# Feed-forward SiLU on the scalar engine issued over two groups at a time, with a four-slot g_full

A Trainium2 kernel in raw Bass, reviewed for correctness before it was run.

## The reference

~~~python
import numpy as np
import jax
import jax.numpy as jnp
def _softmax(x, axis=-1):
    return jax.nn.softmax(x, axis=axis)
def _gelu(x):
    return jax.nn.gelu(x, approximate=True)
def _silu(x):
    return jax.nn.silu(x)
def _sigmoid(x):
    return jax.nn.sigmoid(x)
def _layernorm(x, axis=-1, eps=1e-05):
    m = jnp.mean(x, axis=axis, keepdims=True)
    v = jnp.var(x, axis=axis, keepdims=True)
    return (x - m) / jnp.sqrt(v + eps)
def _scatter_add(tgt, idx, src, axis=0):
    return tgt.at[idx].add(src)
def _segment_sum(src, seg, n):
    return jax.ops.segment_sum(src, seg, n)
kernel_name = 'mk_macaron_d1_jaxref_r4_1f1334'
def setup_inputs(seed: int=0):
    np.random.seed(seed)
    _w = jnp.asarray
    def _L0_attn_setup():
        import jax, jax.numpy as jnp
        import numpy as np
        B, T, D, N = (8, 512, 256, 64)
        key = jax.random.key(seed)
        ks = jax.random.split(key, 6)
        sD = 1.0 / np.sqrt(D)
        sN = 1.0 / np.sqrt(N)
        return {'x': jax.random.normal(ks[0], (B, T, D), dtype=jnp.float32), 'Wa': jax.random.normal(ks[1], (D, N), dtype=jnp.float32) * sD, 'ba': jnp.zeros((N,), jnp.float32), 'Wb': jax.random.normal(ks[2], (D, N), dtype=jnp.float32) * sD, 'bb': jnp.zeros((N,), jnp.float32), 'Wc': jax.random.normal(ks[3], (D, N), dtype=jnp.float32) * sD, 'bc': jnp.zeros((N,), jnp.float32), 'Wd': jax.random.normal(ks[4], (D, D), dtype=jnp.float32) * sD, 'bd': jnp.zeros((D,), jnp.float32), 'Wy': jax.random.normal(ks[5], (N, D), dtype=jnp.float32) * sN, 'by': jnp.zeros((D,), jnp.float32)}
    _L0_attn_in = _L0_attn_setup()
    def _L0_ffn_setup():
        import jax, jax.numpy as jnp
        import numpy as np
        B, S, H, F, G = (8, 512, 256, 1024, 128)
        EPS = 1e-05
        def _dequant(q, scales, g):
            K, N = q.shape
            w = (q.astype(jnp.float32) - 128.0).reshape(K // g, g, N) * scales[:, None, :]
            return w.reshape(K, N)
        key = jax.random.key(seed)
        ks = jax.random.split(key, 8)
        x = jax.random.normal(ks[0], (B, S, H), dtype=jnp.float32)
        ln_gamma = jnp.ones((H,), jnp.float32)
        ln_beta = jnp.zeros((H,), jnp.float32)
        fc1_q = jax.random.randint(ks[1], (H, F), 0, 64, dtype=jnp.int32)
        fc2_q = jax.random.randint(ks[2], (F, H), 0, 64, dtype=jnp.int32)
        fc1_scales = jax.random.uniform(ks[3], (H // G, F), jnp.float32) * 0.02 + 0.001
        fc2_scales = jax.random.uniform(ks[4], (F // G, H), jnp.float32) * 0.02 + 0.001
        fc1_bias = jax.random.normal(ks[5], (F,), jnp.float32) * 0.02
        fc2_bias = jax.random.normal(ks[6], (H,), jnp.float32) * 0.02
        return {'x': x, 'ln_gamma': ln_gamma, 'ln_beta': ln_beta, 'fc1_q': fc1_q, 'fc1_scales': fc1_scales, 'fc1_bias': fc1_bias, 'fc2_q': fc2_q, 'fc2_scales': fc2_scales, 'fc2_bias': fc2_bias}
    _L0_ffn_in = _L0_ffn_setup()
    _d = {'L0_attn_x': _L0_attn_in['x'], 'L0_attn_Wa': _L0_attn_in['Wa'], 'L0_attn_ba': _L0_attn_in['ba'], 'L0_attn_Wb': _L0_attn_in['Wb'], 'L0_attn_bb': _L0_attn_in['bb'], 'L0_attn_Wc': _L0_attn_in['Wc'], 'L0_attn_bc': _L0_attn_in['bc'], 'L0_attn_Wd': _L0_attn_in['Wd'], 'L0_attn_bd': _L0_attn_in['bd'], 'L0_attn_Wy': _L0_attn_in['Wy'], 'L0_attn_by': _L0_attn_in['by'], 'L0_ffn_ln_gamma': _L0_ffn_in['ln_gamma'], 'L0_ffn_ln_beta': _L0_ffn_in['ln_beta'], 'L0_ffn_fc1_q': _L0_ffn_in['fc1_q'], 'L0_ffn_fc1_scales': _L0_ffn_in['fc1_scales'], 'L0_ffn_fc1_bias': _L0_ffn_in['fc1_bias'], 'L0_ffn_fc2_q': _L0_ffn_in['fc2_q'], 'L0_ffn_fc2_scales': _L0_ffn_in['fc2_scales'], 'L0_ffn_fc2_bias': _L0_ffn_in['fc2_bias']}
    _x0 = _d['L0_attn_x']
    _d['L0_attn_x'] = jax.random.normal(jax.random.fold_in(jax.random.key(seed), 1), (8, 1024, 256), dtype=_x0.dtype)
    del _x0
    return _d
def reference(L0_attn_x, L0_attn_Wa, L0_attn_ba, L0_attn_Wb, L0_attn_bb, L0_attn_Wc, L0_attn_bc, L0_attn_Wd, L0_attn_bd, L0_attn_Wy, L0_attn_by, L0_ffn_ln_gamma, L0_ffn_ln_beta, L0_ffn_fc1_q, L0_ffn_fc1_scales, L0_ffn_fc1_bias, L0_ffn_fc2_q, L0_ffn_fc2_scales, L0_ffn_fc2_bias):
    def _L0_attn_ref(x, Wa, ba, Wb, bb, Wc, bc, Wd, bd, Wy, by):
        import jax, jax.numpy as jnp
        import numpy as np
        B, T, D, N = (8, 512, 256, 64)
        a = jax.nn.sigmoid(jnp.einsum('btd,dn->btn', x, Wa) + ba)
        b = jnp.einsum('btd,dn->btn', x, Wb) + bb
        c = jnp.tanh(jnp.einsum('btd,dn->btn', x, Wc) + bc)
        d = jnp.einsum('btd,de->bte', x, Wd) + bd
        def step(s, abc):
            at, bt, ct = abc
            s = at * s + (1.0 - at) * bt
            return (s, ct * s)
        aT = jnp.swapaxes(a, 0, 1)
        bT = jnp.swapaxes(b, 0, 1)
        cT = jnp.swapaxes(c, 0, 1)
        s0 = jnp.zeros((x.shape[0], Wa.shape[1]), x.dtype)
        _, csT = jax.lax.scan(step, s0, (aT, bT, cT))
        cs = jnp.swapaxes(csT, 0, 1)
        y = jnp.einsum('btn,nd->btd', cs, Wy) + by + d
        return y
    def _L0_ffn_ref(x, ln_gamma, ln_beta, fc1_q, fc1_scales, fc1_bias, fc2_q, fc2_scales, fc2_bias):
        import jax, jax.numpy as jnp
        import numpy as np
        B, S, H, F, G = (8, 512, 256, 1024, 128)
        EPS = 1e-05
        def _dequant(q, scales, g):
            K, N = q.shape
            w = (q.astype(jnp.float32) - 128.0).reshape(K // g, g, N) * scales[:, None, :]
            return w.reshape(K, N)
        residual = x
        mu = jnp.mean(x, axis=-1, keepdims=True)
        var = jnp.mean(jnp.square(x - mu), axis=-1, keepdims=True)
        h = (x - mu) * jax.lax.rsqrt(var + EPS) * ln_gamma + ln_beta
        hf = h.reshape(-1, H)
        w1 = _dequant(fc1_q, fc1_scales, G)
        y = hf @ w1 + fc1_bias
        y = jax.nn.silu(y)
        w2 = _dequant(fc2_q, fc2_scales, G)
        z = y @ w2 + fc2_bias
        return residual + 0.5 * z.reshape(residual.shape)
    x = L0_attn_x
    x = x + 0.5 * _L0_ffn_ref(_layernorm(x, axis=-1), L0_ffn_ln_gamma, L0_ffn_ln_beta, L0_ffn_fc1_q, L0_ffn_fc1_scales, L0_ffn_fc1_bias, L0_ffn_fc2_q, L0_ffn_fc2_scales, L0_ffn_fc2_bias)
    x = x + _L0_attn_ref(_layernorm(x, axis=-1), L0_attn_Wa, L0_attn_ba, L0_attn_Wb, L0_attn_bb, L0_attn_Wc, L0_attn_bc, L0_attn_Wd, L0_attn_bd, L0_attn_Wy, L0_attn_by)
    x = x + 0.5 * _L0_ffn_ref(_layernorm(x, axis=-1), L0_ffn_ln_gamma, L0_ffn_ln_beta, L0_ffn_fc1_q, L0_ffn_fc1_scales, L0_ffn_fc1_bias, L0_ffn_fc2_q, L0_ffn_fc2_scales, L0_ffn_fc2_bias)
    return x
_drawn_inputs = setup_inputs
def setup_inputs(seed=0):
    import zlib
    import numpy as np
    out = dict(_drawn_inputs(seed))
    spreads = {'L0_attn_ba': (0.0, 2.0),
     'L0_attn_bb': (0.0, 2.0),
     'L0_attn_bc': (0.0, 2.0),
     'L0_attn_bd': (0.0, 2.0),
     'L0_attn_by': (0.0, 2.0),
     'L0_ffn_ln_gamma': (1.0, 0.2),
     'L0_ffn_ln_beta': (0.0, 0.1)}
    factors = {'L0_attn_Wa': 8.0,
     'L0_attn_Wb': 8.0,
     'L0_attn_Wc': 8.0,
     'L0_attn_Wd': 61.685,
     'L0_attn_Wy': 8.0,
     'L0_ffn_fc1_bias': 60.275,
     'L0_ffn_fc2_bias': 200.0}
    for name, (base, spread) in spreads.items():
        noise = np.random.default_rng([zlib.crc32(name.encode()), seed]).standard_normal(out[name].shape)
        drawn = base * np.exp(spread * noise) if base else spread * noise
        out[name] = jnp.asarray(drawn.astype(out[name].dtype))
    for name, factor in factors.items():
        out[name] = (out[name] * factor).astype(out[name].dtype)
    return out
~~~

## The kernel before

This version passed the check below.

Parts that the change does not touch are left out, as marked.

~~~python
from contextlib import ExitStack
import concourse.bass as bass
from concourse import mybir
ALU = mybir.AluOpType
ACT = mybir.ActivationFunctionType
AX = mybir.AxisListType
F32 = mybir.dt.float32
F32R = mybir.dt.float32r
I32 = mybir.dt.int32
P = 128
TILE = 512
SUB = TILE // P
LAG = 4
WIDE = 4096.0
EPS = 1e-5
ZERO_POINT = 128.0
def macaron_kernel(nc, x, wa, ba, wb, bb, wc, bc, wd, bd, wy, by, gamma, beta,
                   q1, s1, b1, q2, s2, b2, out):
    B, S, D = x.shape
    N = wa.shape[1]
    F = q1.shape[1]
    NT = B * S // TILE
    KC = D // P
    FC = F // P
    PAIRS = (NT - 4) // 2
    NATIVE = 2
    SPLIT = FC - NATIVE
    SUMS = SPLIT + 1
    BANKS = (((1, 1, 2, 1, 0, 2, 1, 0), (0, 0, 0, 2, 1, 0, 2, 1)),
             ((2, 2, 1, 2, 0, 1, 2, 0), (0, 0, 0, 1, 2, 0, 1, 2)))
    RESIDUAL_AT = (1, 2)
    STATISTICS_AT = 4
    RSQRT_AT = 6
    NORMALISE_AT = 7
    TURN_AT = (1, 3)
    TURN_OUT_AT = (1, 2, 3, 4)
    LOWER_PART_AT = (3, 5)
    TURN_BACK_AT = (5, 7)
    ADD_AT = (5, 7)
    assert KC == 2 and 2 * N == P and S == 2 * TILE and FC == 8 and NT % 2 == 0
    assert s1.shape[0] == KC and s2.shape[0] == FC
    x_view = x.rearrange("b s d -> (b s) d").rearrange("(t a p) d -> p t a d", p=P, a=SUB)
    out_view = out.rearrange("b s d -> (b s) d").rearrange("(t a p) d -> p t a d", p=P, a=SUB)
    R_S1, R_B1 = 0, KC * FC
    R_S2 = R_B1 + FC
    R_B2 = R_S2 + FC * KC
    R_GAMMA = R_B2 + KC
    R_BETA = R_GAMMA + KC
    R_AB = R_BETA + KC
    R_C = R_AB + 1
    ROWS = R_C + 1
    with ExitStack() as ctx:
        def sb(name, shape, dt=F32):
            return ctx.enter_context(nc.sbuf_tensor(name, shape, dt))
        def sem(name):
            return ctx.enter_context(nc.semaphore(name))
        resid = sb("resid", [P, NT, SUB, D])
        q1_int = sb("q1_int", [P, KC, F], I32)
        q2_int = sb("q2_int", [P, FC, D], I32)
        q1_sb = sb("q1_sb", [P, KC, F], F32R)
        q1_low = sb("q1_low", [P, KC, F], F32R)
        q2_sb = sb("q2_sb", [P, SPLIT, D], F32R)
        q2_low = sb("q2_low", [P, SPLIT, D], F32R)
        w2_full = sb("w2_full", [P, NATIVE, D])
        largest = sb("largest", [P, 4])
        wide_flag = sb("wide_flag", [1, 1], I32)
        wab_sb = sb("wab_sb", [P, KC, 2 * N])
        wd_sb = sb("wd_sb", [P, KC, D])
        wc_parts = sb("wc_parts", [P, KC, 2, N], F32R)
        wy_hi = sb("wy_hi", [P, D], F32R)
        wy_lo = sb("wy_lo", [P, D], F32R)
        bias_parts = sb("bias_parts", [N, 2, D], F32R)
        ones = sb("ones", [N, P], F32R)
        rows = sb("rows", [ROWS, P])
        cols = sb("cols", [P, ROWS])
        ident = sb("ident", [P, P])
        minus_half = sb("minus_half", [P, 2, SUB])
        stats = sb("stats", [P, SUB, 6])
        mean_var = sb("mean_var", [P, SUB, 2])
        neg_mean = sb("neg_mean", [P, SUB])
        var_terms = sb("var_terms", [P, 2, SUB])
        rstd = sb("rstd", [P, 2, SUB])
        shift = sb("shift", [P, 2, SUB])
        res_scale = sb("res_scale", [P, SUB])
        wait_holder = sb("wait_holder", [P, 1])
        silu_table = sb("silu_table", [P, 1])
        xhat = sb("xhat", [P, SUB, D])
        h_full = sb("h_full", [P, KC, TILE])
        h_hi = sb("h_hi", [P, 2, KC, TILE], F32R)
        h_lo = sb("h_lo", [P, 2, KC, TILE], F32R)
        u_sb = sb("u_sb", [P, 2, TILE])
        y_sb = sb("y_sb", [P, 4, TILE])
        g_full = sb("g_full", [P, 2, TILE])
        g_native = sb("g_native", [P, NATIVE, TILE])
        g_hi = sb("g_hi", [P, 4, TILE], F32R)
        g_lo = sb("g_lo", [P, 4, TILE], F32R)
        z_acc = sb("z_acc", [P, 2, KC, TILE])
        s2_wide = z_acc[:, 0, :, :].rearrange("p k n -> p (k n)")[:, 0:NATIVE * D].rearrange(
            "p (g d) -> p g d", g=NATIVE)
        assert FC * D == 2 * KC * TILE
        xn = q2_int[:, :, :].bitcast(F32).rearrange("p g d -> p (g d)")\
            .rearrange("p (b k n) -> p b k n", b=2, k=KC)
        xn_hi, xn_lo = h_hi, h_lo
        a_sb, b_sb, c_sb = u_sb[0:N, :, :], y_sb[0:N, 0:2, :], g_full[0:N, :, :]
        drive, state = y_sb[0:N, 2:4, :], z_acc[0:N, 0, :, :]
        scratch = q1_int[:, :, :].bitcast(F32).rearrange("p k f -> p (k f)").rearrange("p (b n) -> p b n", n=TILE)
        c_part, c_sum, cs_full = (scratch[0:N, i, :] for i in range(3))
        cs_parts = sb("cs_parts", [P, 2, TILE], F32R)
        raw = resid[:, NT - 1, :, :].rearrange("p a d -> p (a d)")
        bias_raw = raw[0:N, 0:2 * D].rearrange("p (b d) -> p b d", b=2)
        wy_raw = raw[:, 2 * D:3 * D]
        wc_raw = raw[:, 3 * D:3 * D + KC * N].rearrange("p (k n) -> p k n", k=KC)
        ps_fc1 = ctx.enter_context(nc.psum_tensor("ps_fc1", [P, 2, KC, TILE], F32))
        ps_z = ctx.enter_context(nc.psum_tensor("ps_z", [P, 3, TILE], F32))
        ps_tr = ctx.enter_context(nc.psum_tensor("ps_tr", [P, TILE], F32))
        ps_tr2 = ps_z[:, 2, :]
        back_banks = (ps_tr[:, :], ps_fc1[:, 0, 0, :])
        ps_ab = ps_z[:, 0, :]
        ps_c = ps_z[:, 1, :]
        ps_mix = ps_fc1
        x_loaded = [sem("x_loaded_even"), sem("x_loaded_odd")]
        rows_zero = sem("rows_zero")
        rows_loaded = sem("rows_loaded")
        mixer_rows_loaded = sem("mixer_rows_loaded")
        q1_loaded = sem("q1_loaded")
        q2_loaded = sem("q2_loaded")
        mixer_loaded = sem("mixer_loaded")
        ident_zero = sem("ident_zero")
        consts_ready = sem("consts_ready")
        rows_turned = sem("rows_turned")
        cols_ready = sem("cols_ready")
        q1_ready = sem("q1_ready")
        q2_ready = sem("q2_ready")
        s2_loaded = sem("s2_loaded")
        w2_int_ready = sem("w2_int_ready")
        w2_ready = sem("w2_ready")
        largest_found = sem("largest_found")
        largest_turned = sem("largest_turned")
        flag_ready = sem("flag_ready")
        wide_full = sem("wide_full")
        wide_ready = sem("wide_ready")
        raw_zero = sem("raw_zero")
        mixer_rounded = sem("mixer_rounded")
        mixer_ready = sem("mixer_ready")
        stored = sem("stored")
        stats_done = sem("stats_done")
        aggr_done = sem("aggr_done")
        terms_ready = sem("terms_ready")
        rstd_ready = sem("rstd_ready")
        shift_ready = sem("shift_ready")
        xhat_ready = sem("xhat_ready")
        resid_scaled = sem("resid_scaled")
# ... lines 153 to 157 left out
        u_ready = sem("u_ready")
        y_ready = sem("y_ready")
        g_hi_ready = sem("g_hi_ready")
        g_ready = sem("g_ready")
        fc2_done = sem("fc2_done")
        z_added = [sem(f"z{n}_added") for n in range(KC)]
        back_done = sem("back_done")
# ... lines 165 to 180 left out
        def col(r):
            return cols[:, r:r + 1]
        def wait(eng, signal, count):
            if type(count) is not int or count > 0:
                eng.wait_ge(signal, count)
        def native(g):
            return g < NATIVE
        def added_after(g):
            return max(g - NATIVE + 2, 1)
        def split_count(ff, g):
            return SPLIT * ff + (g - NATIVE)
        def split_slot(g, par):
            return (g - NATIVE + SPLIT * par) % 4
        def slot_free(step, g):
            return 2 * step - (6 if g - 4 >= NATIVE else 2 * (FC - SPLIT) + 6)
        def bank_of(g, n, par):
            return ps_z[:, BANKS[par][n][g], :]
# ... lines 198 to 218 left out
        def _(sp):
# ... lines 220 to 255 left out
            sp.wait_ge(stored, 16 * NT)
        @block.gpsimd
        def _(pool):
            nc.gpsimd.memset(rows[:, :], 0.0).then_inc(rows_zero, 1)
            nc.gpsimd.memset(ident[:, :], 0.0).then_inc(ident_zero, 1)
            pool.wait_ge(ident_zero, 1)
            nc.gpsimd.affine_select(out=ident[:, :], in_=ident[:, :], compare_op=ALU.not_equal, fill=1.0,
                                    base=0, pattern=[[-1, P]], channel_multiplier=1).then_inc(consts_ready, 1)
            pool.wait_ge(consts_ready, 1)
            nc.gpsimd.memset(minus_half[:, :, :], -0.5).then_inc(consts_ready, 1)
            pool.wait_ge(consts_ready, 2)
            nc.gpsimd.memset(bias_raw, 0.0).then_inc(raw_zero, 1)
            for v, r, at in ((ba, R_AB, 0), (bb, R_AB, N), (bc, R_C, N)):
                pool.dma_start(rows[r:r + 1, at:at + N],
                               v.rearrange("(a n) -> a n", a=1)).then_inc(mixer_rows_loaded, 16)
            def rsqrt(ln, twice):
                pool.wait_ge(aggr_done, ln + 1)
                wait(pool, xhat_ready, ln)
                n = 2 if twice else 1
                if twice:
                    nc.gpsimd.tensor_scalar(var_terms[:, 0, :], mean_var[:, :, 1], 1.0 + EPS, EPS * EPS,
                                            ALU.mult, ALU.add)
                    nc.gpsimd.tensor_scalar(var_terms[:, 1, :], mean_var[:, :, 1], 4.0, 4.0 * EPS,
                                            ALU.mult, ALU.add)
                else:
                    nc.gpsimd.tensor_scalar(var_terms[:, 0, :], mean_var[:, :, 1], 1.0, EPS, ALU.mult, ALU.add)
                nc.gpsimd.tensor_scalar(neg_mean[:, :], mean_var[:, :, 0], -1.0, 0.0, ALU.mult,
                                        ALU.add).then_inc(terms_ready, 1)
                pool.wait_ge(terms_ready, ln + 1)
                nc.gpsimd.tensor_tensor(rstd[:, 0:n, :], var_terms[:, 0:n, :], minus_half[:, 0:n, :],
                                        ALU.pow).then_inc(rstd_ready, 1)
                pool.wait_ge(rstd_ready, ln + 1)
                if twice:
                    nc.gpsimd.tensor_scalar(res_scale[:, :], rstd[:, 1, :], 1.0, 1.0, ALU.mult, ALU.add)
                means = neg_mean[:, :].rearrange("p (o a) -> p o a", o=1).broadcast_to([P, n, SUB])
                nc.gpsimd.tensor_tensor(shift[:, 0:n, :], rstd[:, 0:n, :], means, ALU.mult).then_inc(shift_ready, 1)
            def normalise(ln, t, blocks=range(SUB)):
                if blocks[0] == 0:
                    pool.wait_ge(shift_ready, ln + 1)
                    wait(pool, turned, 2 * ln)
                for a in blocks:
                    last = nc.gpsimd.tensor_scalar(xhat[:, a, :], resid[:, t, a, :], rstd[:, 0, a:a + 1],
                                                   shift[:, 0, a:a + 1], ALU.mult, ALU.add)
                if blocks[-1] == SUB - 1:
                    last.then_inc(xhat_ready, 1)
            def residual(ln, t, blocks=range(SUB)):
                if blocks[0] == 0:
                    pool.wait_ge(xhat_ready, ln + 1)
                for a in blocks:
                    last = nc.gpsimd.tensor_scalar(resid[:, t, a, :], resid[:, t, a, :], res_scale[:, a:a + 1],
                                                   shift[:, 1, a:a + 1], ALU.mult, ALU.add)
                if blocks[-1] == SUB - 1:
                    last.then_inc(resid_scaled, 1)
            def h_low(ln, ff, par, c):
                pool.wait_ge(h_hi_ready, 2 * ff + (c + 1))
                wait(pool, fc1_done, FC * ff - FC)
                nc.gpsimd.tensor_tensor(h_lo[:, par, c, :], h_full[:, c, :], h_hi[:, par, c, :].bitcast(F32),
                                        ALU.subtract).then_inc(h_ready, 1)
            def g_low(ff, g, par):
                if native(g):
                    return
                step, slot = FC * ff + g, split_slot(g, par)
                pool.wait_ge(g_hi_ready, step + 1)
                wait(pool, fc2_done, slot_free(step, g))
                nc.gpsimd.tensor_tensor(g_lo[:, slot, :], g_full[:, g % 2, :], g_hi[:, slot, :].bitcast(F32),
                                        ALU.subtract).then_inc(g_ready, 1)
            def xn_low(t, par, c):
                pool.wait_ge(turned_out, 2 * t + (2 * NT + c + 1))
                nc.gpsimd.tensor_tensor(xn_lo[:, par, c, :], xn[:, par, c, :], xn_hi[:, par, c, :].bitcast(F32),
                                        ALU.subtract).then_inc(xn_ready, 1)
            def cs_low(t, par):
                pool.wait_ge(cs_hi_ready, t + 1)
                if t == NT - 2:
                    pool.wait_ge(resid_scaled, NT + 1)
                elif t == NT - 1:
                    pool.wait_ge(h_ready, 2 * NT + 2)
                else:
                    pool.wait_ge(xn_ready, 2 * t + 4)
                nc.gpsimd.tensor_tensor(cs_parts[N:2 * N, par, :], cs_full, cs_parts[0:N, par, :].bitcast(F32),
                                        ALU.subtract).then_inc(cs_lo_ready, 1)
                pool.wait_ge(cs_lo_ready, t + 1)
            def feed_forward(ff0, ln0):
                def tile(t, par, before, behind):
                    ff, ln = t + ff0, t + ln0
                    for f in range(FC):
                        if f >= 1:
                            g_low(ff, f - 1, par)
                        elif before:
                            g_low(ff - 1, FC - 1, 1 - par)
                        if f in LOWER_PART_AT:
                            if behind >= 1:
                                h_low(ln + 1, ff + 1, 1 - par, LOWER_PART_AT.index(f))
                            elif ff0 == 0:
                                xn_low(0, 0, LOWER_PART_AT.index(f))
                        if behind >= 2 or ff0 == 0:
                            t2, twice = (t + 2, True) if behind >= 2 else (1 - behind, False)
                            if f == RSQRT_AT:
                                rsqrt(ln + 2, twice)
                            if f == NORMALISE_AT:
                                normalise(ln + 2, t2)
                        if behind >= 1 and f in RESIDUAL_AT:
                            residual(ln + 1, t + 1, halves[RESIDUAL_AT.index(f)])
                if ff0 == 0:
                    rsqrt(ln0, True)
                    normalise(ln0, 0)
                    residual(ln0, 0)
                    for c in range(KC):
                        h_low(ln0, ff0, 0, c)
                    rsqrt(ln0 + 1, True)
                    normalise(ln0 + 1, 1)
                    pool.wait_ge(s2_loaded, 16)
                    pool.wait_ge(w2_int_ready, 1)
                    nc.gpsimd.tensor_tensor(w2_full[:, :, :], w2_full[:, :, :], s2_wide,
                                            ALU.mult).then_inc(w2_ready, 1)
                each_tile(tile)
# ... lines 371 to 374 left out
                    cs_low(t - 1, 1 - par)
                twice = behind < 2
                rsqrt(t + (NT + 2), twice)
                for c in range(KC):
                    if behind:
                        xn_low(t + 1, 1 - par, c)
                    else:
                        h_low(2 * NT, NT, 0, c)
                if behind == 1:
                    residual(t + (NT + 2), 0)
            each_tile(mixer_tile)
            cs_low(NT - 1, 1)
            feed_forward(NT, 2 * NT)
        @block.scalar
        def _(act):
            act.dma_start(q1_int[:, :, :], q1.rearrange("(k p) f -> p k f", p=P)).then_inc(q1_loaded, 16)
            act.dma_start(q2_int[:, :, :], q2.rearrange("(g p) d -> p g d", p=P)).then_inc(q2_loaded, 16)
            act.wait_ge(consts_ready, 2)
            nc.scalar.activation(silu_table[:, :], minus_half[:, 0, 0:1], ACT.Silu)
            act.wait_ge(q1_loaded, 16)
            nc.scalar.activation(q1_sb[:, :, :], q1_int[:, :, :], ACT.Copy, bias=-ZERO_POINT).then_inc(q1_ready, 1)
            act.wait_ge(rows_turned, 1)
            nc.scalar.activation(cols[:, :], ps_tr2[:, 0:ROWS], ACT.Copy).then_inc(cols_ready, 1)
            act.wait_ge(q2_loaded, 16)
            nc.scalar.activation(q2_sb[:, :, :], q2_int[:, NATIVE:FC, :], ACT.Copy,
                                 bias=-ZERO_POINT).then_inc(q2_ready, 1)
            act.wait_ge(cols_ready, 1)
            def affine(ln, ff, par, c, outs=(0, 1), bank=ps_tr):
                if 0 in outs:
                    act.wait_ge(turned, 2 * ln + (c + 1))
                    wait(act, h_ready, 2 * ff + (c - 1))
                    nc.scalar.activation(h_full[:, c, :], bank[:, :], ACT.Identity, bias=col(R_BETA + c),
                                         scale=col(R_GAMMA + c)).then_inc(turned_out, 1)
                if 1 in outs:
                    act.wait_ge(turned_out, 2 * ln + (c + 1))
                    wait(act, fc1_done, FC * ff - FC)
                    nc.scalar.activation(h_hi[:, par, c, :], h_full[:, c, :], ACT.Copy).then_inc(h_hi_ready, 1)
            def first_group(step, f):
                act.wait_ge(fc1_done, step + 1)
                wait(act, y_ready, step - 1)
                nc.scalar.activation(u_sb[:, f % 2, :], ps_fc1[:, f % 2, 0, :], ACT.Identity,
                                     bias=col(R_B1 + f), scale=col(R_S1 + f)).then_inc(u_ready, 1)
            def first_sum(ff, par):
                for n in range(KC):
                    act.wait_ge(fc2_done, 2 * (FC * ff + (NATIVE - 1)) + (n + 1))
                    wait(act, back_done, 2 * ff - 2)
                    nc.scalar.activation(z_acc[:, par, n, :], bank_of(NATIVE - 1, n, par), ACT.Identity,
                                         bias=col(R_B2 + n)).then_inc(z_added[n], 1)
            def silu(ff, g, par):
                step = FC * ff + g
                act.wait_ge(y_ready, step + 1)
                if native(g):
                    wait(act, fc2_done, 2 * step - 14)
                    nc.scalar.activation(g_native[:, g, :], y_sb[:, g % 4, :], ACT.Silu).then_inc(g_hi_ready, 1)
                    return
                wait(act, g_ready, split_count(ff, g) - 1)
                nc.scalar.activation(g_full[:, g % 2, :], y_sb[:, g % 4, :], ACT.Silu)
                wait(act, fc2_done, slot_free(step, g))
                nc.scalar.activation(g_hi[:, split_slot(g, par), :], y_sb[:, g % 4, :],
                                     ACT.Silu).then_inc(g_hi_ready, 1)
            def turn_out(t, par, c, outs=(0, 1), bank=ps_tr):
                if 0 in outs:
                    act.wait_ge(turned, 2 * t + (2 * NT + c + 1))
                    nc.scalar.activation(xn[:, par, c, :], bank[:, :], ACT.Copy)
                if 1 in outs:
                    if type(t) is int and t < 2:
                        act.wait_ge(fc1_done, FC * (NT - 1 + t))
                    nc.scalar.activation(xn_hi[:, par, c, :], bank[:, :], ACT.Copy).then_inc(turned_out, 1)
            def feed_forward(ff0, ln0):
                def tile(t, par, before, behind):
                    ff, ln = t + ff0, t + ln0
                    for f in range(FC):
                        first_group(FC * ff + f, f)
                        if f >= 1:
                            silu(ff, f - 1, par)
                        elif before:
                            silu(ff - 1, FC - 1, 1 - par)
                        if f in TURN_OUT_AT:
                            c, rounded = divmod(TURN_OUT_AT.index(f), 2)
                            if behind:
                                affine(ln + 1, ff + 1, 1 - par, c, (rounded,))
                            elif ff0 == 0:
                                turn_out(0, 0, c, (rounded,))
                        if f - LAG == NATIVE - 1:
                            first_sum(ff, par)
                if ff0 == 0:
                    for c in range(KC):
                        affine(ln0, ff0, 0, c, bank=(ps_tr, ps_tr2)[c])
                    nc.scalar.activation(w2_full[:, :, :], q2_int[:, 0:NATIVE, :], ACT.Copy,
                                         bias=-ZERO_POINT).then_inc(w2_int_ready, 1)
                over_tiles(act, tile)
                silu(ff0 + NT - 1, FC - 1, 1)
            feed_forward(0, 0)
            def mixer_tile(t, par, before, behind):
                act.wait_ge(ab_done, t + 1)
                nc.scalar.activation(a_sb[:, par, :], ps_ab[0:N, :], ACT.Sigmoid,
                                     bias=cols[0:N, R_AB:R_AB + 1]).then_inc(a_ready, 1)
                nc.scalar.activation(b_sb[:, par, :], ps_ab[N:2 * N, :], ACT.Identity,
                                     bias=cols[N:2 * N, R_AB:R_AB + 1]).then_inc(b_ready, 1)
                act.wait_ge(c_done, t + 1)
                nc.scalar.activation(c_part, ps_c[N:2 * N, :], ACT.Identity,
                                     bias=cols[N:2 * N, R_C:R_C + 1]).then_inc(c_part_ready, 1)
                for c in range(KC) if before else ():
                    if behind:
                        turn_out(t + 1, 1 - par, c, bank=(ps_tr, ps_tr2)[c])
                    else:
                        affine(2 * NT, NT, 0, c, bank=(ps_tr, ps_tr2)[c])
                act.wait_ge(c_sum_ready, t + 1)
                nc.scalar.activation(c_sb[:, par, :], c_sum, ACT.Tanh).then_inc(c_ready, 1)
                normalise(t + (NT + 2), 1 - behind if behind < 2 else t + 2)
                if not behind:
                    nc.scalar.activation(silu_table[:, :], minus_half[:, 0, 0:1], ACT.Silu)
                act.wait_ge(cs_ready, t + 1)
                wait(act, mix_done, 2 * t - 2)
                nc.scalar.activation(cs_parts[0:N, par, :], cs_full, ACT.Copy).then_inc(cs_hi_ready, 1)
            def normalise(ln, t):
                act.wait_ge(shift_ready, ln + 1)
                act.wait_ge(turned, 2 * ln)
                for a in range(SUB):
                    last = nc.scalar.activation(xhat[:, a, :], resid[:, t, a, :], ACT.Identity,
                                                bias=shift[:, 0, a:a + 1], scale=rstd[:, 0, a:a + 1])
                last.then_inc(xhat_ready, 1)
            for c in range(KC):
                turn_out(1, 1, c)
            over_tiles(act, mixer_tile)
            feed_forward(NT, 2 * NT)
        @block.vector
        def _(dve):
            def statistics(t):
                for a in range(SUB):
                    last = nc.vector.bn_stats(stats[:, a, :], resid[:, t, a, :])
                last.then_inc(stats_done, 1)
            def variance(ln):
                dve.wait_ge(stats_done, ln + 1)
                wait(dve, terms_ready, ln)
                nc.vector.memset(wait_holder[:, :], 0.0)
                for a in range(SUB):
                    last = nc.vector.bn_aggr(mean_var[:, a, :], stats[:, a, :])
                last.then_inc(aggr_done, 1)
            def second_group(step, f):
                dve.wait_ge(u_ready, step + 1)
                wait(dve, g_hi_ready, step - 3)
                nc.vector.scalar_tensor_tensor(out=y_sb[:, f % 4, :], in0=ps_fc1[:, f % 2, 1, :],
                                               scalar=col(R_S1 + FC + f), in1=u_sb[:, f % 2, :],
                                               op0=ALU.mult, op1=ALU.add).then_inc(y_ready, 1)
            def add_group(ff, g, par, parts=range(KC)):
                for n in parts if not native(g) else ():
                    dve.wait_ge(fc2_done, 2 * (FC * ff + g) + (n + 1))
                    dve.wait_ge(z_added[n], SUMS * ff + (added_after(g) - 1))
                    z = z_acc[:, par, n, :]
# ... lines 525 to 533 left out
            def feed_forward(ff0, ln0):
                def tile(t, par, before, behind):
                    ff, ln = t + ff0, t + ln0
                    for f in range(FC):
# ... lines 538 to 542 left out
                        if before or here:
                            add_group(*group, range(1, KC))
                        if ff0 and not before and f == 0:
                            for half in range(2):
                                add_mixer(NT - 1, 1, half)
                        if ff0 == 0 and not before and f == 3:
                            prepare_mixer()
                        if (behind >= 2 or ff0 == 0) and f == STATISTICS_AT:
                            if behind >= 2 and ff0 == 0:
                                dve.wait_ge(x_loaded[par], 8 * t + (32 if par == 0 else 24))
                            statistics(t + 2 if behind >= 2 else 1 - behind)
                            variance(ln + 2)
                        if before and f in ADD_AT:
                            add_ffn(ff - 1, t - 1, ADD_AT.index(f))
                if ff0 == 0:
# ... lines 558 to 619 left out
            def scan(t, par):
                dve.wait_ge(b_ready, t + 1)
                nc.vector.scalar_tensor_tensor(out=drive[:, par, :], in0=a_sb[:, par, :], scalar=1.0,
                                               in1=b_sb[:, par, :], op0=ALU.subtract,
                                               op1=ALU.mult).then_inc(drive_ready, 1)
                dve.wait_ge(drive_ready, t + 1)
                nc.vector.tensor_tensor_scan(state[:, par, :], a_sb[:, par, :], drive[:, par, :],
                                             state[:, 0, TILE - 1:TILE] if par else 0.0,
                                             ALU.mult, ALU.subtract).then_inc(state_ready, 1)
            def mixer_tile(t, par, before, behind):
# ... lines 630 to 641 left out
                dve.wait_ge(c_ready, t + 1)
                wait(dve, cs_lo_ready, t)
                nc.vector.tensor_tensor(cs_full, c_sb[:, par, :], state[:, par, :], ALU.mult).then_inc(cs_ready, 1)
            over_tiles(dve, mixer_tile)
            feed_forward(NT, 2 * NT)
        @block.tensor
        def _(pe):
# ... lines 649 to 652 left out
            def turn(ln, c, bank=ps_tr, banks=1):
                pe.wait_ge(xhat_ready, ln + 1)
                wait(pe, turned_out, 2 * ln + (c - banks + 1))
                for a in range(SUB):
                    last = nc.tensor.transpose(bank[:, a * P:(a + 1) * P], xhat[:, a, c * P:(c + 1) * P],
                                               ident[:, :])
                last.then_inc(turned, 1)
            def products(out, pairs, start=True, stop=True):
                for i, (w, v) in enumerate(pairs):
                    last = nc.tensor.matmul(out, w, v, start=start and i == 0, stop=stop and i == len(pairs) - 1)
                return last
            def fc1(step, ff, f, par):
                if f == 0:
                    pe.wait_ge(h_ready, 2 * ff + 2)
                wait(pe, y_ready, step - 1)
                for k in range(KC):
                    last = products(ps_fc1[:, f % 2, k, :],
# ... lines 670 to 672 left out
            def fc2(ff, g, par):
                if native(g):
                    if type(ff) is int and ff == 0 and g == 0:
                        pe.wait_ge(w2_ready, 1)
                    pe.wait_ge(g_hi_ready, FC * ff + (g + 1))
                else:
                    pe.wait_ge(g_ready, split_count(ff, g) + 1)
                for n in range(KC):
                    if g == 0 or not native(g):
                        chunk, count = filled_before(BANKS[par][n][g], g, n, ff, par)
                        wait(pe, z_added[chunk], count)
                    at = slice(n * P, (n + 1) * P)
                    if native(g):
                        last = nc.tensor.matmul(bank_of(g, n, par), w2_full[:, g, at], g_native[:, g, :],
                                                start=g == 0, stop=g == NATIVE - 1)
                    else:
                        last = products(bank_of(g, n, par), [(w[:, g - NATIVE, at], v[:, split_slot(g, par), :])
                                                             for w in q2_parts for v in (g_hi, g_lo)])
                    last.then_inc(fc2_done, 1)
            def turn_back(ff, par, half, turns, bank=back_banks[0]):
                for n in range(KC):
                    pe.wait_ge(z_added[n], SUMS * ff + SUMS)
                pe.wait_ge(turned_out, turns)
                wait(pe, ffn_added, 2 * ff + (half if bank is back_banks[0] else 0))
                for a in range(2):
                    at = (2 * half + a) * P
# ... lines 699 to 702 left out
            def feed_forward(ff0, ln0):
                def tile(t, par, before, behind):
                    ff, ln = t + ff0, t + ln0
                    for f in range(FC):
                        fc1(FC * ff + f, ff, f, par)
                        if f >= LAG:
                            fc2(ff, f - LAG, par)
                        elif before:
                            fc2(ff - 1, FC + f - LAG, 1 - par)
                        if (behind or ff0 == 0) and f in TURN_AT:
                            if f == TURN_AT[0]:
                                wait(pe, ffn_added, 2 * ff - 2)
                            turn(ln + 1, TURN_AT.index(f))
                        if ff0 and not before and f == 0:
                            y_products(NT - 1, 1)
                            pe.wait_ge(mix_added, 2 * NT)
                        if before and f in TURN_BACK_AT:
                            turn_back(ff - 1, 1 - par, TURN_BACK_AT.index(f),
                                      2 * ln + (4 if behind or ff0 == 0 else 2))
                over_tiles(pe, tile)
                end = ff0 + NT
                for f in range(LAG):
                    fc2(end - 1, FC + f - LAG, 1)
                    if ff0 == 0 and f < 2:
                        if f == 0:
                            pe.wait_ge(mixer_ready, 1)
                            pe.wait_ge(turned_out, 2 * NT + 2)
                            pe.wait_ge(y_ready, FC * NT - 1)
                        d_products(0, 0, f)
                        if f == 0:
# ... lines 733 to 746 left out
            def y_products(t, par):
                pe.wait_ge(cs_lo_ready, t + 1)
                for a in range(SUB):
                    for w in (wy_hi, wy_lo):
                        mm = nc.tensor.matmul(ps_mix[:, par, a // 2, (a % 2) * D:(a % 2 + 1) * D],
                                              cs_parts[:, par, a * P:(a + 1) * P], w[:, :], start=False,
                                              stop=a % 2 == 1 and w is wy_lo, skip_group_check=True)
                    if a % 2:
                        mm.then_inc(mix_done, 1)
# ... lines 756 to 758 left out
            def mixer_tile(t, par, before, behind):
# ... lines 760 to 781 left out
                if before == 2:
                    y_products(t - 1, 1 - par)
                wait(pe, mix_added, 2 * t - 2)
                for half in range(2):
                    d_products(t, par, half)
# ... lines 787 to 808 left out
_INS = ['L0_attn_x', 'L0_attn_Wa', 'L0_attn_ba', 'L0_attn_Wb', 'L0_attn_bb', 'L0_attn_Wc', 'L0_attn_bc',
# ... lines 810 to 812 left out
def kernel(**inputs):
# ... lines 814 to 819 left out
    for name in _INS:
        a = _np.ascontiguousarray(inputs[name])
        arrays[f"in_{name}"] = a
        args.append(nc.dram_tensor(f"in_{name}", a.shape, _mybir.dt.from_np(a.dtype), kind="ExternalInput").ap())
    shape = inputs['L0_attn_x'].shape
    out = nc.dram_tensor("out_x", shape, _mybir.dt.float32, kind="ExternalOutput").ap()
# ... lines 826 to 829 left out
~~~

## The change

The scalar engine issued the SiLU activations one group of 512 columns at a time. The change issues one activation over two adjacent groups, so the fixed cost per instruction is paid half as often. `g_full` grows from two to four slots and takes the same slot index as `g_hi` and `g_lo`, so that a pair always lands in two neighbouring slots. The semaphore `g_hi_ready` rises by two per pair, and the scalar engine's waits move to cover both members.

~~~diff
--- before.py
+++ after.py
@@ -89,9 +89,9 @@
         h_hi = sb("h_hi", [P, 2, KC, TILE], F32R)
         h_lo = sb("h_lo", [P, 2, KC, TILE], F32R)
         u_sb = sb("u_sb", [P, 2, TILE])
         y_sb = sb("y_sb", [P, 4, TILE])
-        g_full = sb("g_full", [P, 2, TILE])
+        g_full = sb("g_full", [P, 4, TILE])
         g_native = sb("g_native", [P, NATIVE, TILE])
         g_hi = sb("g_hi", [P, 4, TILE], F32R)
         g_lo = sb("g_lo", [P, 4, TILE], F32R)
         z_acc = sb("z_acc", [P, 2, KC, TILE])
@@ -100,9 +100,9 @@
         assert FC * D == 2 * KC * TILE
         xn = q2_int[:, :, :].bitcast(F32).rearrange("p g d -> p (g d)")\
             .rearrange("p (b k n) -> p b k n", b=2, k=KC)
         xn_hi, xn_lo = h_hi, h_lo
-        a_sb, b_sb, c_sb = u_sb[0:N, :, :], y_sb[0:N, 0:2, :], g_full[0:N, :, :]
+        a_sb, b_sb, c_sb = u_sb[0:N, :, :], y_sb[0:N, 0:2, :], g_full[0:N, 0:2, :]
         drive, state = y_sb[0:N, 2:4, :], z_acc[0:N, 0, :, :]
         scratch = q1_int[:, :, :].bitcast(F32).rearrange("p k f -> p (k f)").rearrange("p (b n) -> p b n", n=TILE)
         c_part, c_sum, cs_full = (scratch[0:N, i, :] for i in range(3))
         cs_parts = sb("cs_parts", [P, 2, TILE], F32R)
@@ -316,9 +316,9 @@
                     return
                 step, slot = FC * ff + g, split_slot(g, par)
                 pool.wait_ge(g_hi_ready, step + 1)
                 wait(pool, fc2_done, slot_free(step, g))
-                nc.gpsimd.tensor_tensor(g_lo[:, slot, :], g_full[:, g % 2, :], g_hi[:, slot, :].bitcast(F32),
+                nc.gpsimd.tensor_tensor(g_lo[:, slot, :], g_full[:, slot, :], g_hi[:, slot, :].bitcast(F32),
                                         ALU.subtract).then_inc(g_ready, 1)
             def xn_low(t, par, c):
                 pool.wait_ge(turned_out, 2 * t + (2 * NT + c + 1))
                 nc.gpsimd.tensor_tensor(xn_lo[:, par, c, :], xn[:, par, c, :], xn_hi[:, par, c, :].bitcast(F32),
@@ -419,20 +419,21 @@
                     act.wait_ge(fc2_done, 2 * (FC * ff + (NATIVE - 1)) + (n + 1))
                     wait(act, back_done, 2 * ff - 2)
                     nc.scalar.activation(z_acc[:, par, n, :], bank_of(NATIVE - 1, n, par), ACT.Identity,
                                          bias=col(R_B2 + n)).then_inc(z_added[n], 1)
-            def silu(ff, g, par):
+            def silu_pair(ff, g, par):
                 step = FC * ff + g
-                act.wait_ge(y_ready, step + 1)
+                both = slice(g % 4, g % 4 + 2)
+                act.wait_ge(y_ready, step + 2)
                 if native(g):
-                    wait(act, fc2_done, 2 * step - 14)
-                    nc.scalar.activation(g_native[:, g, :], y_sb[:, g % 4, :], ACT.Silu).then_inc(g_hi_ready, 1)
+                    wait(act, fc2_done, 2 * step - 2 * FC + 4)
+                    nc.scalar.activation(g_native[:, g:g + 2, :], y_sb[:, both, :], ACT.Silu).then_inc(g_hi_ready, 2)
                     return
-                wait(act, g_ready, split_count(ff, g) - 1)
-                nc.scalar.activation(g_full[:, g % 2, :], y_sb[:, g % 4, :], ACT.Silu)
-                wait(act, fc2_done, slot_free(step, g))
-                nc.scalar.activation(g_hi[:, split_slot(g, par), :], y_sb[:, g % 4, :],
-                                     ACT.Silu).then_inc(g_hi_ready, 1)
+                slot = split_slot(g, par)
+                wait(act, g_ready, split_count(ff, g) - 2)
+                nc.scalar.activation(g_full[:, slot:slot + 2, :], y_sb[:, both, :], ACT.Silu)
+                wait(act, fc2_done, slot_free(step, g) + 2)
+                nc.scalar.activation(g_hi[:, slot:slot + 2, :], y_sb[:, both, :], ACT.Silu).then_inc(g_hi_ready, 2)
             def turn_out(t, par, c, outs=(0, 1), bank=ps_tr):
                 if 0 in outs:
                     act.wait_ge(turned, 2 * t + (2 * NT + c + 1))
                     nc.scalar.activation(xn[:, par, c, :], bank[:, :], ACT.Copy)
@@ -444,12 +445,12 @@
                 def tile(t, par, before, behind):
                     ff, ln = t + ff0, t + ln0
                     for f in range(FC):
                         first_group(FC * ff + f, f)
-                        if f >= 1:
-                            silu(ff, f - 1, par)
-                        elif before:
-                            silu(ff - 1, FC - 1, 1 - par)
+                        if f % 2 == 0 and f:
+                            silu_pair(ff, f - 2, par)
+                        elif f == 0 and before:
+                            silu_pair(ff - 1, FC - 2, 1 - par)
                         if f in TURN_OUT_AT:
                             c, rounded = divmod(TURN_OUT_AT.index(f), 2)
                             if behind:
                                 affine(ln + 1, ff + 1, 1 - par, c, (rounded,))
@@ -462,9 +463,9 @@
                         affine(ln0, ff0, 0, c, bank=(ps_tr, ps_tr2)[c])
                     nc.scalar.activation(w2_full[:, :, :], q2_int[:, 0:NATIVE, :], ACT.Copy,
                                          bias=-ZERO_POINT).then_inc(w2_int_ready, 1)
                 over_tiles(act, tile)
-                silu(ff0 + NT - 1, FC - 1, 1)
+                silu_pair(ff0 + NT - 1, FC - 2, 1)
             feed_forward(0, 0)
             def mixer_tile(t, par, before, behind):
                 act.wait_ge(ab_done, t + 1)
                 nc.scalar.activation(a_sb[:, par, :], ps_ab[0:N, :], ACT.Sigmoid,
~~~

## The check

The check is the build for the chip, then a run in the instruction-level simulator with its race detector on. The run must end, and the outputs must be finite and agree with the reference within bounds. The ways it can end:

A. it passes
B. a data race: two accesses to the same memory (SBUF, PSUM or DRAM) that nothing orders, a PSUM bank conflict among them
C. a semaphore race: a wait that different increments can meet, or an increment or clear that is not ordered with a wait and can change what the wait sees
D. deadlock or hang: instructions wait on each other for ever, whether the build finds the cycle, the simulator stops, or the run times out
E. NaN or inf turns up in an output or on the way
F. wrong values: finite, but they differ from the reference by more than the check allows
G. a read of memory that was never written or still holds another tile's data, or an access out of bounds
H. the build refuses the kernel: no space, an operand or instruction that the hardware rules do not allow, or a check of the builder such as low-precision accumulation
I. the chip stops the program with an error

## The review, before the run

**Slots.** `split_slot` is `(g - 2 + 6*par) % 4`. For par 0, g = 2, 4, 6 give 0, 2, 0; for par 1 they give 2, 0, 2. `slot:slot+2` therefore never wraps. `both` is 0:2 or 2:4 in `y_sb`. `NATIVE` is 2, so no pair straddles the native boundary. `g_low` now reads `g_full[:, slot, :]`, the slot that ACT writes.

**g_full reuse.** Let a pair have split indices i and i+1. It overwrites i-4 and i-3. ACT waits for `g_ready` at `split_count - 2` = i-2, so index i-3 has been read. Safe; the same wait covers Pool's reads of `g_hi`.

**g_hi reuse by PE.** The second member needs `slot_free(step+1, g+1)`, which equals `slot_free(step, g) + 2`, because both members take the same branch.
- g=2: 16ff-4, the previous tile's g=5, issued by PE at f=1.
- g=4: 16ff, the previous tile's g=7, issued at f=3.
- g=6: 16ff+8, this tile's g=3, issued at f=7.

Each is issued before ACT needs it, at f=4, f=6 and the next f=0.

**g_native.** `2*step - 2*FC + 4` is 16ff-12 at g=0, so both native groups of the previous tile have been consumed.

**y_sb.** ACT waits `y_ready >= step + 2`, so both members are written. DVE waits `g_hi_ready >= step - 3`. Step 4 needs 1 and the counter is at 2; step 6 needs 3 and it is at 4. The total is still 8 per feed-forward tile, so later counts do not drift. The jump over odd values is harmless to `wait_ge`.

**Deadlock.** Odd groups are delivered at the same f as before; even groups come one f later. Pool runs in order, so three Pool steps now sit behind a later ACT trip.
- f=3: `g_low(2)` waits for ACT f=4, then `h_low` c=0 follows. ACT up to f=4 needs `h_ready` only from the previous tile.
- f=5: `g_low(4)` waits for ACT f=6, then `h_low` c=1 follows. ACT f=6 needs `fc1(6)` and `second_group(5)`, neither behind that `h_low`.
- f=7: `g_low(6)` waits for ACT at the next f=0, then `normalise` follows. ACT there needs the next `fc1` f=0, whose `h_ready` came at Pool f=5. PE's `turn`, which needs the normalised tile, is at f=1, after that `fc1`.

PE reads g at f=g+4 and ACT has delivered by f=g+2, so `fc2` and DVE's adds behind it are not caught in a cycle. The last tile's pair is issued straight after the loop, before `turn_out(1, 1, c)`; it needs only g=3's `fc2` and `y_ready` 8NT.

**Mixer aliases.** `c_sb` is now `g_full[0:N, 0:2, :]`. Its last feed-forward readers are `g_low` of g=4 and 5; PE's `fc2` waits on their `g_ready`, and the mixer reaches ACT's Tanh through `c_done` and `c_sum_ready`. On the way back ACT has waited `cs_ready` for every mixer tile before overwriting. `drive` in `y_sb` 2:4 follows the last pair through `b_ready` and through the final `fc2` chain.

**Space.** The visible tensors come to about 192 KiB per partition before and 196 KiB after. The Trainium skill's SBUF page gives about 208 KiB usable on trn2, so the extra 4 KiB fits.

**Early trips and numerics.** Negative or zero Python counts are skipped by `wait`. All slots are written before being read. The per-element arithmetic, and the rounding of `g_hi` with its residual in `g_lo`, are unchanged.

**Least trusted place.** `.then_inc(g_hi_ready, 2)` on a compute instruction: every other visible increment is 1 or 16. The Trainium skill's overview lists compute semaphores as rising by 1, which could be a builder rule. It reads as a convention, and `then_inc` takes an explicit count. Second is the Pool order at f=7, which the trace above closes.

A 78%, B 4%, C 2%, D 6%, E 1%, F 2%, G 1%, H 5%, I 1%.

Forecast: A

## The result

The version failed with a semaphore race.

~~~text
SemaphoreRace: Activation (I-1959) increments semaphore 144:z1_added from 7 to 8 and is not ordered after PE (I-5051)'s wait for it >= 7, which can be met by DVE (I-3244) (incremented it to 7) and also by this update: on hardware the wait may pass after either.
~~~

## The repair

A later version passed the same check. Against the failing version:

~~~diff
--- before.py
+++ after.py
@@ -412,18 +412,19 @@
             def first_group(step, f):
                 act.wait_ge(fc1_done, step + 1)
                 wait(act, y_ready, step - 1)
                 nc.scalar.activation(u_sb[:, f % 2, :], ps_fc1[:, f % 2, 0, :], ACT.Identity,
                                      bias=col(R_B1 + f), scale=col(R_S1 + f)).then_inc(u_ready, 1)
             def first_sum(ff, par):
                 for n in range(KC):
                     act.wait_ge(fc2_done, 2 * (FC * ff + (NATIVE - 1)) + (n + 1))
                     wait(act, back_done, 2 * ff - 2)
+                    wait(act, z_added[n], SUMS * ff)
                     nc.scalar.activation(z_acc[:, par, n, :], bank_of(NATIVE - 1, n, par), ACT.Identity,
                                          bias=col(R_B2 + n)).then_inc(z_added[n], 1)
             def silu_pair(ff, g, par):
                 step = FC * ff + g
                 both = slice(g % 4, g % 4 + 2)
                 act.wait_ge(y_ready, step + 2)
                 if native(g):
                     wait(act, fc2_done, 2 * step - 2 * FC + 4)
                     nc.scalar.activation(g_native[:, g:g + 2, :], y_sb[:, both, :], ACT.Silu).then_inc(g_hi_ready, 2)
~~~

## Why

**The counter.** `z_added[n]` rises `SUMS` = 7 times per feed-forward tile. The scalar engine raises it once in `first_sum`. The vector engine's `add_group` raises it for g = 2 to 7; its increment is in left-out lines, but its wait `SUMS * ff + (added_after(g) - 1)` fixes the count. The step from 7 to 8 on `z1_added` is therefore `first_sum` of ff = 1, n = 1. The step to 7 is the vector engine's last addition of ff = 0, g = 7.

**What `first_sum` waits for.** It runs at f = 5, from `f - LAG == NATIVE - 1`. For ff = 1, n = 1 its own waits are `fc2_done` >= 20, which comes from the tensor engine's g = 1, and `back_done` >= 0, which `wait` skips. Neither names the vector engine's last addition. That order had come from the waits issued before it on the scalar engine.

- Before the change, f = 5 ran `first_group(13, 5)`, with `y_ready` >= 12, and then `silu(ff, 4, par)`, with `y_ready` >= 13.
- After it, `if f % 2 == 0 and f:` issues nothing at f = 5. The last pair was g = 2 at f = 4, with `y_ready` >= 12, and `first_group` again asks for 12.

So `first_sum` no longer follows `second_group` of step 12, only that of step 11. The tensor engine gives no more: `fc1` at f = 5 also waits for 12. Issue order on the vector engine puts the addition of g = 7, n = 1 before step 12 if it stands between the two steps. The visible `add_group(*group, range(1, KC))` in each trip fits that, but the lines around it are left out. The earlier version's pass and this message agree with that place.

**How the message follows.** With no order between the two, the scalar engine could raise the counter from 6 to 7 before the vector engine's addition. A tensor-engine wait for 7 would then pass on the wrong increment. `turn_back` for ff = 0 has such a wait, `SUMS * ff + SUMS`, at f = 5 and f = 7 of the next tile. By `BANKS`, `fc2(1, 2, ...)` for n = 0 probably has one too: its bank 1 was last filled by g = 7, n = 1 of ff = 0. Which of these is I-5051 is not settled, though `fc1` at f = 6 first waits for `y_ready` >= 13, so with the addition before step 12 only the wait at f = 5 can pass ahead of it.

Only `z1_added` is named. By `BANKS`, `fc2(1, 0, ...)` for n = 1 takes bank 0, last filled by g = 7, n = 0. It would wait for `z_added[0]` >= 7 before the `fc2_done` that `first_sum` needs. No such wait covers n = 1 that early. `filled_before` is left out, so this is an inference.

**The repair.** `wait(act, z_added[n], SUMS * ff)` makes the scalar engine see 7 before it adds its own one. The counter can then reach 7 only through the vector engine, so a wait for 7 means that the addition is done. It cures the fault for every ff, because it states the order at the increment itself. It does not place the increment after the tensor engine's wait; the checker accepts it because the increment to 7 is already ordered before.

The four-slot `g_full`, the slot index in `g_low`, the `c_sb` slice, the shifted `fc2_done` and `g_ready` waits and `then_inc(g_hi_ready, 2)` have no part in the message; the repair leaves them as they were.

## On a chip

It could do harm: if the vector engine were late, `turn_back` at f = 5 could transpose `z_acc` before its last addition and give finite wrong values. In the simulated run the increments came in the right order, so how often the chip would lose this race is not shown. This rests on the code and on the Trainium skill's architecture overview, which says that engines run in parallel and are ordered only by semaphores.

## The review in hindsight

The review gave C 2% and forecast a pass. It never mentions `z_added` or `first_sum`. The gap lies beside the step "ACT waits `y_ready >= step + 2`, so both members are written." That is true, but it treats the wait only as a guard for `y_sb`. It was assumed, without a check, that nothing else relied on the SiLU step's own wait for `y_ready` in every trip.

The deadlock trace noted that even groups now come one f later, but asked only whether anyone would wait for ever, not which later scalar-engine instruction had lost a predecessor. Its remark that "later counts do not drift" concerned `g_hi_ready` alone.

The code showed the risk. `z_added` is raised by the scalar engine in `first_sum`, and the vector engine's count is fixed by `added_after`. Listing the waits before `first_sum` at f = 5 gives `y_ready` 13 in the old code and 12 in the new one, while `back_done` is skipped at ff = 1. With no wait on `z_added` in `first_sum`, its order after the previous tile's additions needed proof. The left-out lines hide the exact place of the addition, but not the lost wait.

The slot and reuse arithmetic was not contradicted by the run.

## What to carry to other kernels

When instructions are merged or moved, list the waits that vanish from each trip and ask what later instructions of that engine relied on them, beyond the buffer they seem to guard. Give special care to a semaphore that two engines increment: where a wait counts only some of the increments, each one that it does not count should be ordered after the ones it counts or after the wait, or the wait can be met by the wrong one. A direct wait on the expected count before the increment, as in the repair, keeps that order independent of the surrounding schedule.
